# A change to a kernel

A Trainium2 kernel in raw Bass. Each change is traced through the code before it is run; then its result is given, and at the end why.

## The inputs

The reference program's inputs, by name, type and shape:

~~~text
L0_attn_x: float32 [8, 512, 128]
L0_attn_w_qkv: float32 [384, 128]
L0_attn_w_proj: float32 [128, 128]
L0_attn_b_proj: float32 [128]
L0_ffn_gamma: float32 [128]
L0_ffn_beta: float32 [128]
L0_ffn_Wg: float32 [8, 128]
L0_ffn_W1: float32 [8, 128, 512]
L0_ffn_b1: float32 [8, 512]
L0_ffn_W2: float32 [8, 512, 128]
L0_ffn_b2: float32 [8, 128]
L0_c: float32 [8, 128]
L0_wmod: float32 [128, 768]
L1_attn_Wq: float32 [128, 128]
L1_attn_bq: float32 [128]
L1_attn_Wk: float32 [128, 128]
L1_attn_bk: float32 [128]
L1_attn_Wv: float32 [128, 1024]
L1_attn_bv: float32 [1024]
L1_attn_gamma: float32 [128]
L1_attn_beta: float32 [128]
L1_ffn_gate_w: float32 [8, 128]
L1_ffn_expert_w: float32 [8, 128, 128]
L1_c: float32 [8, 128]
L1_wmod: float32 [128, 768]
~~~

## The kernel

This version passes the check below. Parts that the changes do not touch are left out, as marked.

~~~python
import concourse.bass as bass
from concourse import mybir
from contextlib import ExitStack
f32 = mybir.dt.float32
bf16 = mybir.dt.bfloat16
ALU = mybir.AluOpType
ACT = mybir.ActivationFunctionType
AX = mybir.AxisListType
P = 128
B, S, D = 8, 512, 128
PAIRS = B // 2
NT = 2 * S // P
# ... lines 13 to 15 left out
E = 8
F = 512
FC = F // P
H0, DH0 = 16, 8
H1, DH1 = 8, 16
KX = DH0 * H0 + H0
# ... lines 22 to 28 stand in the diff
    def loop(self, i, stage):
        self.base += self.n
        self.i, self.stage, self.per, self.n = i, stage, STEPS[stage], 0
    def end(self, turns):
        assert self.n == self.per, (self.stage, self.n, "steps in a turn, not", self.per)
        self.base, self.i, self.n = self.base + turns * self.per, None, 0
    def count(self, ins):
        ins.then_inc(self.sem, 1)
        self.n += 1
    def wait(self, back=0):
        if self.i is None:
            self.eng.wait_ge(self.sem, self.base + self.n - back)
        else:
            self.eng.wait_ge(self.sem, self.i * self.per + (self.base + self.n - back))
    def link(self, ins):
        self.count(ins)
        self.wait()
def build(nc, io, out):
    ctx = ExitStack()
    with ctx:
        ctx.enter_context(nc.allow_non_contiguous_dma(reason="small weights, laid out by columns once"))
        def sb(name, shape, dt=f32):
            return ctx.enter_context(nc.sbuf_tensor(name, shape, dt))
        def sem(name):
            return ctx.enter_context(nc.semaphore(name))
        X = sb("X", [P, PAIRS * NT, D])
        modb = sb("modb", [P, 2, PAIRS, 6, D])
        gbias = sb("gbias", [P, PAIRS, D])
        identf = sb("identf", [P, P])
# ... lines 58 to 63 left out
        expT = sb("expT", [P, E, D])
        wgT = sb("wgT", [P, E])
# ... lines 66 to 75 stand in the diff
        gam1 = sb("gam1", [P, 1])
        bet1 = sb("bet1", [P, 1])
        wqkv1 = sb("wqkv1", [P, 3, D])
        bqkv1 = sb("bqkv1", [P, 3, D])
        Hb = sb("Hb", [P, NT, D])
        Zb = sb("Zb", [P, NT, D])
        xT = sb("xT", [P, NT * P])
        st = sb("st", [P, NT, 6])
        mom = sb("mom", [P, NT, 2])
# ... lines 85 to 88 left out
        rstd = sb("rstd", [P, NT])
        A1 = sb("A1", [P, 16384])
        A2 = sb("A2", [P, 6144])
        PS = ctx.enter_context(nc.psum_tensor("PS", [P, 8, 512], f32))
        PSf = PS[:, :, :].rearrange("p b n -> p (b n)")
# ... lines 94 to 100 stand in the diff
        a2 = A2[:, :]
        wv_raw = a1[:, 0:8 * D].rearrange("p (o j) -> p o j", j=8)
        bv_raw = a1[:, 8 * D:16 * D].rearrange("p (o j) -> p o j", j=8)
        wmod = a1[:, 16 * D:28 * D].rearrange("p (l n) -> p l n", l=2)
# ... lines 105 to 107 left out
        def modrow(blk, pair, j):
            return modb[:, blk, pair, j, :].unsqueeze(1).broadcast_to([P, NT, D])
        def tiles(buf, pair):
            return buf[:, bass.ds(pair * NT, NT), :]
        s_silu, s_mod, s_modc, s_wT, s_wTc, s_wx = (sem(n) for n in (
            "silu_exp", "mod_in_psum", "mod_copied", "weights_transposed", "weights_copied", "weights_in_place"))
# ... lines 114 to 122 stand in the diff
                                    "qk", "v", "term1", "rest", "terms", "scores", "maxsplit", "maxT", "scoresT",
                                    "probs", "pv", "out", "outT", "x"))
        c_free = [sem(f"c_banks{k}_free") for k in range(2)]
        t_out = [sem(f"c_terms_out{k}") for k in range(2)]
        s_in = [sem(f"c_stacks_in{k}") for k in range(2)]
        m_in = [sem(f"c_max_in{k}") for k in range(2)]
        k_in = sem("c_pattern_in")
        split = [nc.dram_tensor(f"split{k}", [2, 3, P, S], bf16, kind="Internal").ap() for k in range(2)]
        d_h, d_tr, d_hT, d_lg, d_mm, d_sel, d_x, d_out = (
            sem("d_" + n) for n in ("h", "tr", "hT", "logits", "expert", "selected", "x", "out"))
        def stats_and_normalise(v, own, src, dst, turn, done=None):
            for t in range(NT):
                last = nc.vector.bn_stats(st[:, t, :], src(t))
            last.then_inc(stats_ready, 1)
            v.wait_ge(rstd_ready, turn)
            for t in range(NT):
                last = nc.vector.tensor_scalar(dst[:, t, :], src(t), mom[:, t, 0:1], rstd[:, t:t + 1],
                                               ALU.subtract, ALU.mult)
            if done is None:
                own.link(last)
            else:
                last.then_inc(done, 1)
        def moments(p, own, turn):
            tt = nc.gpsimd.tensor_tensor
            p.wait_ge(stats_ready, turn)
            own.count(tt(mom[:, :, :], st[:, :, 1:3], st[:, :, 4:6], ALU.add))
            own.link(tt(dm[:, :], st[:, :, 1], st[:, :, 4], ALU.subtract))
            own.count(tt(mom[:, :, :], mom[:, :, :], scales[:, :, :], ALU.mult))
            own.link(tt(dm[:, :], dm[:, :], half[:, :], ALU.mult))
            own.link(tt(dm[:, :], dm[:, :], dm[:, :], ALU.mult))
            own.link(tt(dm[:, :], dm[:, :], mom[:, :, 1], ALU.add))
            own.link(tt(dm[:, :], dm[:, :], epst[:, :], ALU.add))
            tt(rstd[:, :], dm[:, :], mhalf[:, :], ALU.pow).then_inc(rstd_ready, 1)
        NORMS = {"A": 1, "B": 2, "C": 2, "D": 1}
        NB = {"A": 0}
# ... lines 158 to 172 left out
        oa, o = take(a1, 2 * S, o)
        oaT, o = take(a1, 2 * S, o)
        k_e, k_r, phik, oa = (x.rearrange("p (b c d) -> p b c d", b=2, c=NC) for x in (k_e, k_r, phik, oa))
        vx = vx.rearrange("p (b c d) -> p b c d", b=2, c=NC)
# ... lines 177 to 201 stand in the diff
        kst = [w2f[:, 2048:4096].bitcast(bf16).rearrange("p (h n) -> p h n", h=H1), kst12[:, 0], kst12[:, 1]]
        terms = [m0f.bitcast(bf16)[:, 3072 * k:3072 * (k + 1)].rearrange("p (t j n) -> p t j n", t=2, j=3)
                 for k in range(2)]
        rest = w1f[:, 0:1024].rearrange("p (t n) -> p t n", t=2)
# ... lines 206 to 211 stand in the diff
        mT = sb("mT", [12, 2, S], bf16)
# ... lines 213 to 216 left out
        dm2 = sb("dm2", [P, 1])
# ... lines 218 to 223 stand in the diff
            if k < HEADS:
                ITEMS.append(("s1", k // H1, k % H1))
            if 0 <= k - LAG < HEADS:
                ITEMS.append(("s2", (k - LAG) // H1, (k - LAG) % H1))
# ... lines 228 to 433 left out
        def stage_c_tensor(pe):
# ... lines 435 to 437 left out
            for at, (kind, b, h, n, u) in enumerate(schedule()):
# ... lines 439 to 505 left out
                if kind == "fin":
                    pe.wait_ge(c_ot, 4 * (b + 1))
                    for g in range(2):
                        ps = take(g)
# ... lines 510 to 513 left out
        def transpose_tiles(pe, src, done):
            for t in range(NT):
                last = nc.tensor.transpose(bank(t // 4)[:, P * (t % 4):P * (t % 4) + P], src[:, t, :], identf[:, :])
                if t % 4 == 3:
                    last.then_inc(done, 1)
        @block.sync
        def _(eng):
            eng.dma_start(cT[:, 0, :], io["L0_c"].rearrange("b d -> d b")).then_inc(ld["c"], 16)
            eng.dma_start(cT[:, 1, :], io["L1_c"].rearrange("b d -> d b")).then_inc(ld["c"], 16)
            eng.dma_start(wmod[:, 0, :], io["L0_wmod"]).then_inc(ld["mod"], 16)
            eng.dma_start(wmod[:, 1, :], io["L1_wmod"]).then_inc(ld["mod"], 16)
            for b in range(B):
                eng.dma_start(X[QL * (b % 2):QL * (b % 2 + 1), NT * (b // 2):NT * (b // 2 + 1), :],
                              io["L0_attn_x"][b].rearrange("(h q) d -> q h d", q=QL)).then_inc(ld["x"], 16)
# ... lines 528 to 538 stand in the diff
                for bb in range(2):
                    eng.dma_start(out[2 * pair + bb].rearrange("(h q) d -> q h d", q=QL),
                                  X[QL * bb:QL * (bb + 1), NT * pair:NT * (pair + 1), :]).then_inc(d_out, 16)
            eng.wait_ge(d_out, 16 * B)
        @block.gpsimd
        def _(p):
            own = Own(p, own_p)
            nc.gpsimd.memset(identf[:, :], 0.0).then_inc(own_p, 1)
# ... lines 547 to 558 left out
            for m in (identf, identb):
                own.count(nc.gpsimd.affine_select(out=m[:, :], in_=m[:, :], compare_op=ALU.not_equal, fill=1.0,
                                                  base=0, pattern=[[-1, P]], channel_multiplier=1))
            own.count(nc.gpsimd.tensor_copy(prio[:, :], cwide[:, 0, 0, 0:E].bitcast(mybir.dt.int32)))
            for c0, cols in ((0, [[-DH0, H0], [0, DH0]]), (D, [[-DH0, H0]])):
                part = blockmask[:, c0:c0 + (D if c0 == 0 else H0)]
                own.wait()
                own.count(nc.gpsimd.affine_select(out=part, in_=part, compare_op=ALU.is_ge, fill=0.0, base=0,
                                                  pattern=cols, channel_multiplier=1))
                own.wait()
                own.count(nc.gpsimd.affine_select(out=part, in_=part, compare_op=ALU.is_ge, fill=0.0, base=DH0 - 1,
# ... lines 570 to 575 stand in the diff
                                                  fill=-1.0, base=-4 * i, pattern=[[-1, 4], [0, S]],
                                                  channel_multiplier=1))
            own.wait()
            nc.gpsimd.memset(rstd[:, :], 0.0).then_inc(consts, 1)
# ... lines 580 to 585 stand in the diff
                with p.Fori(0, PAIRS) as i:
                    own.loop(i, "P" + stage)
                    for j in range(k):
                        moments(p, own, i * k + (NB[stage] + j + 1))
                own.end(PAIRS)
        @block.scalar
        def _(a):
            a.dma_start(wqkv_raw, io["L0_attn_w_qkv"].rearrange("(t p) d -> p t d", p=P)).then_inc(ld["w0"], 16)
            a.dma_start(wproj_raw, io["L0_attn_w_proj"]).then_inc(ld["w0"], 16)
            a.dma_start(exp_raw, io["L1_ffn_expert_w"].rearrange("e f h -> f e h")).then_inc(ld["w0"], 16)
            a.dma_start(bproj[:, :], io["L0_attn_b_proj"].unsqueeze(0).broadcast_to([P, D])).then_inc(ld["bc"], 16)
# ... lines 597 to 613 left out
            with a.Fori(0, PAIRS) as i:
# ... lines 615 to 623 left out
                for bb in range(2):
                    a.wait_ge(a_kv, i * 2 + (bb + 1))
                    kv = bank(4 + 2 * bb, 2).rearrange("p (c n) -> p c n", c=NC)
                    nc.scalar.activation(k_e[:, bb], kv[:, :, 0:D], ACT.Exp)
                    nc.scalar.activation(k_r[:, bb], kv[:, :, 0:D], ACT.Relu)
                    nc.scalar.copy(vx[:, bb, :, 0:D], kv[:, :, D:2 * D]).then_inc(a_act, 1)
                for bb in range(2):
# ... lines 631 to 658 stand in the diff
                    a.wait_ge(d_tr, i * 2 + (j + 1))
                    nc.scalar.copy(xT[:, 512 * j:512 * j + 512], bank(j)).then_inc(d_hT, 1)
        @block.vector
        def _(v):
# ... lines 663 to 667 left out
            v.wait_ge(consts, 1)
# ... lines 669 to 701 left out
            for i in range(PAIRS):
# ... lines 703 to 731 left out
                nc.vector.tensor_tensor(Zb[:, :, :], bank(2, 2).rearrange("p (t d) -> p t d", t=NT),
# ... lines 733 to 802 stand in the diff
                own.loop(i, "D")
                xt = tiles(X, i)
                g = gw
                stats_and_normalise(v, own, lambda t: X[:, i * NT + t, :], Zb, i + (NB["D"] + 1))
                own.link(nc.vector.tensor_tensor(Zb[:, :, :], Zb[:, :, :], modrow(1, i, 4), ALU.mult))
                nc.vector.tensor_tensor(Hb[:, :, :], Zb[:, :, :], modrow(1, i, 3), ALU.add).then_inc(d_h, 1)
                v.wait_ge(d_h, i + 1)
                v.wait_ge(d_lg, i + 1)
                lg = bank(2)[:, 0:NT * E].rearrange("p (t e) -> p t e", t=NT)
# ... lines 812 to 814 left out
                own.link(nc.vector.tensor_reduce(g["m1"], g["w"], axis=AX.X, op=ALU.max))
                own.link(nc.vector.tensor_tensor(g["oh1"], g["w"], over_experts(g["m1"]), ALU.is_equal))
# ... lines 817 to 833 left out
        def _(pe):
# ... lines 835 to 855 left out
            for i in range(PAIRS):
# ... lines 857 to 889 left out
                for t in range(NT):
                    last = nc.tensor.matmul(bank(2 + t // 4)[:, D * (t % 4):D * (t % 4) + D], oaT[:, P * t:P * t + P], wprojT,
# ... lines 892 to 953 stand in the diff
                transpose_tiles(pe, Hb, d_tr)
# ... lines 955 to 976 left out
    arrays, io = {}, {}
# ... lines 978 to 980 left out
        io[name] = nc.dram_tensor(f"in_{name}_dram", a.shape, _mybir.dt.from_np(a.dtype), kind="ExternalInput").ap()
# ... lines 982 to 985 left out
~~~

## The check

Each version is built for the chip and then run in the instruction-level simulator with its race detector on. The run must end, and the outputs must be finite and agree with the reference within bounds. A version can fail by a data race, a semaphore race, a deadlock, NaN or inf, wrong values, a read of memory that it has not written, or a refusal by the build. The simulator fills memory that was never written with NaN and refuses most reads of bytes that still belong to an earlier tile.

## Change 1, to the kernel above

~~~diff
--- before.py
+++ after.py
@@ -22,7 +22,11 @@
 KS = 6 * DH1
 KM = KS + 12
 LAG = 6
-STEPS = {"D": 72, "PA": 7, "PB": 14, "PD": 7}
+TILES = 2 * NT + E - 1
+TG = (TILES + 3) // 4
+WR = 4
+WROW = F + FC * D + FC
+STEPS = {"D": 72, "PA": 7, "PD": 7}
 class Own:
     def __init__(self, eng, sem):
         self.eng, self.sem, self.base, self.n, self.i, self.per = eng, sem, 0, 0, None, 0
@@ -66,10 +70,7 @@
         gateT = sb("gateT", [P, E])
         cT = sb("cT", [P, 2, B])
         cs = sb("cs", [P, 2, B])
-        W1 = sb("W1", [P, E, F])
-        W2 = sb("W2", [P, E, FC, D])
-        b1c = sb("b1c", [P, E, FC])
-        b2r = sb("b2r", [E, D])
+        wbuf = sb("wbuf", [P, 8192])
         bproj = sb("bproj", [P, D])
         gam0 = sb("gam0", [P, 1])
         bet0 = sb("bet0", [P, 1])
@@ -94,7 +95,7 @@
         def bank(b, n=1):
             return PSf[:, 512 * b:512 * (b + n)]
         own_v, own_p, own_a = sem("own_v"), sem("own_p"), sem("own_a")
-        ld = {k: sem("ld_" + k) for k in ("c", "mod", "x", "w0", "wg", "moe", "w1", "v", "bc", "d")}
+        ld = {k: sem("ld_" + k) for k in ("c", "mod", "x", "w0", "wg", "w1", "v", "bc", "d", "wd")}
         consts = sem("consts")
         stats_ready, rstd_ready = sem("stats_ready"), sem("rstd_ready")
         a1 = A1[:, :]
@@ -114,9 +115,16 @@
         a_h, a_tr, a_hT, a_q, a_kv, a_act, a_phi, a_kvx, a_kvb, a_num, a_o, a_oT, a_oTs, a_pr, a_ga = (
             sem("a_" + n) for n in ("h", "tr", "hT", "q", "kv", "act", "phi", "kvx", "kvb", "num", "o", "oT", "oTs",
                                     "proj", "gated"))
-        b_z, b_tr, b_xT, b_lg, b_l, b_e, b_g, b_gT, b_gTs, b_b2, b_mm, b_ge, b_y, b_ac, b_ac0 = (
-            sem("b_" + n) for n in ("z", "tr", "xT", "logits", "shifted", "exp", "gates", "gT", "gTs",
-                                    "b2", "hidden", "gelu", "y", "acc", "acc_begun"))
+        (b_n2, b_h, b_z, b_tr, b_lg, b_l, b_e, b_mask, b_rank, b_et, b_pos, b_xt, b_xe, b_mm, b_ge, b_y, b_ye, b_cb,
+         ga_in, zx) = (
+            sem("b_" + n) for n in ("first_norm", "modulated", "z", "tr", "logits", "shifted", "exp", "mask", "ranks",
+                                    "tile_experts", "slots", "slots_turned", "slots_scaled", "hidden", "gelu", "y", "y_read",
+                                    "combined", "gathered", "slots_zeroed"))
+        b_free = [sem(f"b_banks{k}_free") for k in range(2)]
+        sc_out = [sem(f"b_scattered{k}") for k in range(2)]
+        ys_out = [sem(f"b_y_stored{k}") for k in range(2)]
+        x_in = [sem(f"b_slots_in{k}") for k in range(3)]
+        w_in = [sem(f"b_weights_in{k}") for k in range(4)]
         (c_ready, c_n2, c_h, c_z, c_tr, c_bq, c_bqs, c_wq, c_qk, c_v, c_t1, c_rest, c_T, c_s1, c_mx, c_mt, c_s2, c_p,
          c_pv, c_ot, c_fT, c_x) = (
             sem("c_" + n) for n in ("ready", "first_norm", "modulated", "z", "tr", "bias_turned", "bias", "wq_in_place",
@@ -177,25 +185,49 @@
         kvb = kvb.rearrange("p (b n) -> p b n", b=2)
         rden = rden.rearrange("p (b c h) -> p b c h", b=2, c=NC)
         xTb = xT[:, :].rearrange("p (b n) -> p b n", b=2)
-        hid = a1[:, 0:2 * FC * 512].rearrange("p (r f n) -> p r f n", r=2, f=FC)
-        acc = a1[:, 4096:4096 + NT * D].rearrange("p (t d) -> p t d", t=NT)
-        gb_ = 4096 + NT * D
+        hs = a1[:, 0:1024].rearrange("p (r f n) -> p r f n", r=2, f=FC)
+        xq = a1[:, 1024:2048].rearrange("p (r n) -> p r n", r=2)
+        ys = a1[:, 2048:3072].rearrange("p (r t d) -> p r t d", r=2, d=D)
+        xg = a1[:, 3072:3072 + 24 * D].rearrange("p (t d) -> p t d", d=D)
+        yt = a1[:, 6144:8192].rearrange("p (k t d) -> p k t d", k=2, d=D)
+        gb_ = 9728
         gw = {}
-        for k in ("l", "p", "w", "oh1", "oh2", "p2", "g"):
+        for k in ("l", "p", "w", "oh1", "oh2", "p2"):
             gw[k] = a1[:, gb_:gb_ + NT * E].rearrange("p (t e) -> p t e", t=NT)
             gb_ += NT * E
-        for k in ("m", "s", "t1", "t2", "m1", "den", "rd", "c1", "c2"):
+        for k in ("m", "s", "t1", "t2", "m1", "den", "rd"):
             gw[k] = a1[:, gb_:gb_ + NT]
             gb_ += NT
-        gates = [gw["g"], a1[:, 13312:13312 + NT * E].rearrange("p (t e) -> p t e", t=NT)]
-        xTs = [xT[:, :], a1[:, 12288:12288 + NT * P]]
-        gTs = a1[0:E, gb_:gb_ + NT * P]
+        def small(n, *shape):
+            nonlocal gb_
+            gb_ += n
+            names = "abc"[:len(shape)]
+            x = a1[:, gb_ - n:gb_]
+            return x.rearrange("p (%s) -> p %s" % (" ".join(names), " ".join(names)), **dict(zip(names, shape))) \
+                if len(shape) > 1 else x
+        mask = small((NT + 1) * E, NT + 1, E)
+        cc = small(4 * NT, 2, 2, NT)
+        sq, pm = small(E * E, E, E), small(NT * E, NT, E)
+        tl, st8, en = small(E), small(E), small(E)
+        ex, ef = small(TILES * (E - 1), TILES, E - 1), small(TILES)
+        posf = small(2 * NT, 2, NT)
+        posi = [small(2 * NT, 2, NT).bitcast(mybir.dt.int32) for _ in range(2)]
+        et = [small(TILES).bitcast(mybir.dt.int32) for _ in range(2)]
+        hb = [Hb[:, :, :], small(NT * D, NT, D)]
+        z2 = [small(NT * D, NT, D) for _ in range(2)]
+        wst = wbuf[:, 0:WR * WROW].rearrange("p (r n) -> p r n", r=WR)
+        upper, ones = small(P), small(P)
+        before, thr = small(E * E, E, E), small(24)
+        b2s = small(WR * D, WR, D)
+        assert gb_ <= 16384
+        wd = nc.dram_tensor("experts_by_row", [E, P, WROW], f32, kind="Internal").ap()
+        xs = [nc.dram_tensor(f"slots_in{k}", [TILES * P, D], f32, kind="Internal").ap() for k in range(2)]
+        yd = [nc.dram_tensor(f"slots_out{k}", [TILES * P, D], f32, kind="Internal").ap() for k in range(2)]
         probs = a1.rearrange("p (r h c n) -> p r h c n", r=2, h=4, c=NC)
         def over_experts(x):
             return x.unsqueeze(2).broadcast_to([P, NT, E])
         prio_b = prio[:, :].unsqueeze(1).broadcast_to([P, NT, E])
-        w1f = W1[:, :, :].rearrange("p e f -> p (e f)")
-        w2f = W2[:, :, :, :].rearrange("p e c d -> p (e c d)")
+        w1f, w2f = wbuf[:, 0:4096], wbuf[:, 4096:8192]
         m0f = modb[:, 0].rearrange("p r j d -> p (r j d)")
         kst12 = sb("kst12", [P, 2, H1, S], bf16)
         qst = [a2.bitcast(bf16)[:, H1 * S * k:H1 * S * (k + 1)].rearrange("p (h n) -> p h n", h=H1) for k in range(3)]
@@ -206,6 +238,7 @@
         vv = w1f[:, 1024:4096].rearrange("p (b c h k) -> p b c h k", b=3, c=NC, h=H1)
         OT = w2f[:, 0:2048].rearrange("p (g r b q) -> p g r b q", g=2, r=8, b=2)
         Fb = wa[:, :, :]
+        zero = kst12[:, 1, 0, 0:2 * D].bitcast(f32)
         mxs = sb("mxs", [P, 2, NC, 4])
         mxr = sb("mxr", [P, NC, 4])
         mxt = sb("mxt", [P, 2, NC, 12], bf16)
@@ -218,6 +251,292 @@
         rd1 = bqkv1[:, 0, 0:64].rearrange("p (g r h) -> p g r h", g=2, r=8)
         def psb(b):
             return bank(b).bitcast(bf16)
+        ITEMS_B = []
+        def route(i, kinds):
+            ITEMS_B.extend((kind, i, 0) for kind in kinds)
+        route(0, ("n1", "n2", "n3", "n4", "tr", "lg", "rank", "sc", "xl"))
+        ITEMS_B.append(("xt", 0, 0))
+        AT = {1: ("n1",), 4: ("n2",), 7: ("n3",), 9: ("n4",), 11: ("tr",), 13: ("lg",), 16: ("rank",), 18: ("sc",),
+              20: ("xl",)}
+        for i in range(PAIRS + 1):
+            for T in range(TILES):
+                if i < PAIRS:
+                    ITEMS_B.append(("e", i, T))
+                    if T % 4 == 2 and T // 4 + 1 < TG:
+                        ITEMS_B.append(("xt", i, T // 4 + 1))
+                    if i + 1 < PAIRS and T == TILES - 1:
+                        ITEMS_B.append(("xt", i + 1, 0))
+                if i and T == 2:
+                    ITEMS_B.append(("ga", i - 1, 0))
+                if i and T == 6:
+                    ITEMS_B.append(("cb", i - 1, 0))
+                if i + 1 < PAIRS:
+                    route(i + 1, AT.get(T, ()))
+        TURN_B = {"n1": 1, "n2": 1, "n3": 2, "n4": 2}
+        RING_B = ("tr", "lg", "rank")
+        use_b, u = {}, 0
+        for item in ITEMS_B:
+            use_b[item] = u
+            u += item[0] in RING_B
+        def pair_b(u):
+            return bank(2 * (u % 2), 2)
+        def b_emptied(eng, kind, i):
+            u = use_b[kind, i, 0]
+            eng.wait_ge(b_free[u % 2], u // 2 + 1)
+        def group_end(T):
+            return T % 4 == 3 or T == TILES - 1
+        def stage_b_sync(eng):
+            regs = {}
+            def weights(n):
+                i, T = divmod(n, TILES)
+                if T == 0:
+                    eng.wait_ge(b_et, i + 1)
+                if n >= WR:
+                    eng.wait_ge(b_y, n - WR + 1)
+                e = eng.value_load(et[i % 2][0:1, T:T + 1], min_val=0, max_val=E - 1)
+                eng.dma_start(wst[:, n % WR, :], wd[bass.ds(e, 1)].rearrange("e p n -> p (e n)")).then_inc(w_in[n % WR], 16)
+                eng.dma_start(b2s[0:1, n % WR, :], io["L0_ffn_b2"][bass.ds(e, 1)]).then_inc(w_in[n % WR], 16)
+            eng.wait_ge(ld["wd"], 16 * (1 + FC + FC))
+            for kind, i, T in ITEMS_B:
+                n, q = TILES * i + T, TG * i + T // 4
+                if kind == "xl":
+                    if i == 0:
+                        for k in range(WR - 1):
+                            weights(k)
+                    eng.wait_ge(sc_out[i % 2], 256 * (i // 2 + 1))
+                    for j in range(3):
+                        lo, hi = 8 * j, min(8 * j + 8, TILES)
+                        if i:
+                            eng.wait_ge(b_xt, TG * (i - 1) + 2 * j + 2)
+                        eng.dma_start(xg[:, lo:hi, :], xs[i % 2][P * lo:P * hi].rearrange("(t p) d -> p t d", p=P))\
+                            .then_inc(x_in[j], 16)
+                if kind == "e":
+                    if n + WR - 1 < TILES * PAIRS:
+                        weights(n + WR - 1)
+                    if T >= 2 and group_end(T - 2) or T == TILES - 1:
+                        for k in [T - 2] * group_end(T - 2) + [T] * (T == TILES - 1):
+                            q = TG * i + k // 4
+                            lo, hi = P * (k // 4 * 4), P * (k + 1)
+                            eng.wait_ge(b_ye, q + 1)
+                            eng.dma_start(yd[i % 2][lo:hi].rearrange("(t p) d -> p t d", p=P),
+                                          ys[:, q % 2, 0:(hi - lo) // P, :]).then_inc(ys_out[q % 2], 16)
+        def stage_b_gpsimd(p, own):
+            turn = NB["B"]
+            for kind, i, T in ITEMS_B:
+                if kind == "n1" or kind == "n3":
+                    moments(p, own, NB["B"] + 2 * i + TURN_B[kind])
+                if kind == "n2":
+                    p.wait_ge(b_n2, i + 1)
+                    own.link(nc.gpsimd.tensor_tensor(Zb[:, :, :], Zb[:, :, :], modrow(0, i, 4), ALU.mult))
+                    nc.gpsimd.tensor_tensor(hb[i % 2], Zb[:, :, :], modrow(0, i, 3), ALU.add).then_inc(b_h, 1)
+                if kind == "sc":
+                    p.wait_ge(b_pos, i + 1)
+                    p.wait_ge(b_z, i + 1)
+                    if i == 0:
+                        p.wait_ge(zx, 32)
+                    for k in range(2):
+                        for t in range(NT):
+                            nc.gpsimd.indirect_dma_start(
+                                xs[i % 2], bass.IndirectOffsetOnAxis(ap=posi[i % 2][:, k, t:t + 1], axis=0),
+                                z2[i % 2][:, t, :], None).then_inc(sc_out[i % 2], 16)
+                if kind == "ga":
+                    for k in range(2):
+                        p.wait_ge(ys_out[k], 16 * 3 * (i + 1))
+                    if i:
+                        p.wait_ge(b_cb, i)
+                    for k in range(2):
+                        for t in range(NT):
+                            nc.gpsimd.indirect_dma_start(
+                                yt[:, k, t, :], None, yd[i % 2],
+                                bass.IndirectOffsetOnAxis(ap=posi[i % 2][:, k, t:t + 1], axis=0)).then_inc(ga_in, 16)
+        def stage_b_scalar(a):
+            for kind, i, T in ITEMS_B:
+                n, q, u = TILES * i + T, TG * i + T // 4, use_b[kind, i, T]
+                if kind == "tr":
+                    a.wait_ge(b_tr, i + 1)
+                    for j in range(2):
+                        last = nc.scalar.activation(xT[:, 512 * j:512 * j + 512], pair_b(u)[:, 512 * j:512 * j + 512],
+                                                    ACT.Identity, bias=bet0[:, :], scale=gam0[:, :])
+                    last.then_inc(b_free[u % 2], 1)
+                if kind == "lg":
+                    a.wait_ge(b_l, i + 1)
+                    nc.scalar.activation(gw["p"], gw["l"], ACT.Exp).then_inc(b_e, 1)
+                if kind == "xt":
+                    q = TG * i + T
+                    w = P * min(4, TILES - 4 * T)
+                    a.wait_ge(b_xt, q + 1)
+                    if q >= 2:
+                        a.wait_ge(b_mm, TILES * ((q - 2) // TG) + min(4 * ((q - 2) % TG) + 4, TILES))
+                    nc.scalar.activation(xq[:, q % 2, 0:w], bank(4)[:, 0:w], ACT.Identity, bias=bet0[:, :],
+                                         scale=gam0[:, :]).then_inc(b_xe, 1)
+                if kind == "e":
+                    a.wait_ge(b_mm, n + 1)
+                    if n >= 2:
+                        a.wait_ge(b_y, n - 1)
+                    for fc in range(FC):
+                        last = nc.scalar.activation(hs[:, n % 2, fc, :], bank(5 + n % 2)[:, P * fc:P * fc + P],
+                                                    ACT.Gelu_apprx_tanh, bias=wst[:, n % WR, 2 * F + fc:2 * F + fc + 1])
+                    last.then_inc(b_ge, 1)
+                    for k in [T - 1] * (T > 0 and group_end(T - 1)) + [T] * (T == TILES - 1):
+                        q = TG * i + k // 4
+                        w = P * (k % 4 + 1)
+                        a.wait_ge(b_y, TILES * i + k + 1)
+                        if q >= 2:
+                            a.wait_ge(ys_out[q % 2], 16 * (q // 2))
+                        nc.scalar.copy(ys[:, q % 2, 0:k % 4 + 1, :], bank(7)[:, 0:w].rearrange("p (t d) -> p t d", d=D))\
+                            .then_inc(b_ye, 1)
+        def stage_b_vector(v, own):
+            for kind, i, T in ITEMS_B:
+                u = use_b[kind, i, T]
+                h, z, g = hb[i % 2], z2[i % 2], gw
+                if kind == "n1":
+                    for t in range(NT):
+                        last = nc.vector.bn_stats(st[:, t, :], X[:, i * NT + t, :])
+                    last.then_inc(stats_ready, 1)
+                if kind == "n2":
+                    v.wait_ge(rstd_ready, NB["B"] + 2 * i + 1)
+                    if i:
+                        v.wait_ge(b_h, i)
+                    for t in range(NT):
+                        last = nc.vector.tensor_scalar(Zb[:, t, :], X[:, i * NT + t, :], mom[:, t, 0:1],
+                                                       rstd[:, t:t + 1], ALU.subtract, ALU.mult)
+                    last.then_inc(b_n2, 1)
+                if kind == "n3":
+                    v.wait_ge(b_h, i + 1)
+                    for t in range(NT):
+                        last = nc.vector.bn_stats(st[:, t, :], h[:, t, :])
+                    last.then_inc(stats_ready, 1)
+                if kind == "n4":
+                    v.wait_ge(rstd_ready, NB["B"] + 2 * i + 2)
+                    if i >= 2:
+                        v.wait_ge(sc_out[i % 2], 256 * (i // 2))
+                    for t in range(NT):
+                        last = nc.vector.tensor_scalar(z[:, t, :], h[:, t, :], mom[:, t, 0:1],
+                                                       rstd[:, t:t + 1], ALU.subtract, ALU.mult)
+                    last.then_inc(b_z, 1)
+                if kind == "lg":
+                    v.wait_ge(b_lg, i + 1)
+                    lg = pair_b(u)[:, 0:NT * E].rearrange("p (t e) -> p t e", t=NT)
+                    own.link(nc.vector.tensor_reduce(g["m"], lg, axis=AX.X, op=ALU.max))
+                    nc.vector.tensor_tensor(g["l"], lg, over_experts(g["m"]), ALU.subtract).then_inc(b_l, 1)
+                    v.wait_ge(b_e, i + 1)
+                    own.link(nc.vector.tensor_reduce(g["s"], g["p"], axis=AX.X, op=ALU.add))
+                    own.link(nc.vector.reciprocal(g["s"], g["s"]))
+                    own.link(nc.vector.tensor_tensor(g["p"], g["p"], over_experts(g["s"]), ALU.mult))
+                    def first_of_largest(p, t, oh):
+                        own.link(nc.vector.tensor_reduce(g[t], g[p], axis=AX.X, op=ALU.max))
+                        own.link(nc.vector.tensor_tensor(g["w"], g[p], over_experts(g[t]), ALU.is_ge))
+                        own.link(nc.vector.tensor_tensor(g["w"], g["w"], prio_b, ALU.mult))
+                        own.link(nc.vector.tensor_reduce(g["m1"], g["w"], axis=AX.X, op=ALU.max))
+                        own.link(nc.vector.tensor_tensor(g[oh], g["w"], over_experts(g["m1"]), ALU.is_equal))
+                    first_of_largest("p", "t1", "oh1")
+                    own.link(nc.vector.scalar_tensor_tensor(out=g["p2"], in0=g["oh1"], scalar=-4.0, in1=g["p"],
+                                                            op0=ALU.mult, op1=ALU.add))
+                    first_of_largest("p2", "t2", "oh2")
+                    nc.vector.tensor_tensor(mask[:, 0:NT, :], g["oh1"], g["oh2"], ALU.add).then_inc(b_mask, 1)
+                    own.link(nc.vector.scalar_tensor_tensor(out=g["den"], in0=g["t1"], scalar=1e-9, in1=g["t2"],
+                                                            op0=ALU.add, op1=ALU.add))
+                    own.link(nc.vector.reciprocal(g["rd"], g["den"]))
+                    own.count(nc.vector.tensor_tensor(cc[:, i % 2, 0, :], g["t1"], g["rd"], ALU.mult))
+                    own.link(nc.vector.tensor_tensor(cc[:, i % 2, 1, :], g["t2"], g["rd"], ALU.mult))
+                if kind == "rank":
+                    v.wait_ge(b_rank, i + 1)
+                    R = pair_b(u)[:, 0:(NT + 1) * E].rearrange("p (t e) -> p t e", e=E)
+                    own.link(nc.vector.tensor_tensor(sq[:, :, :], R[:, NT, :].unsqueeze(2).broadcast_to([P, E, 8]),
+                                                     thr[:, 0:8].unsqueeze(1).broadcast_to([P, E, 8]), ALU.is_gt))
+                    own.link(nc.vector.tensor_reduce(tl[:, :], sq[:, :, :], axis=AX.X, op=ALU.add))
+                    own.link(nc.vector.tensor_tensor(sq[:, :, :], tl[:, :].unsqueeze(1).broadcast_to([P, E, E]),
+                                                     before, ALU.mult))
+                    own.link(nc.vector.tensor_reduce(st8[:, :], sq[:, :, :], axis=AX.X, op=ALU.add))
+                    nc.vector.tensor_tensor(pm[:, :, :], R[:, 0:NT, :], st8[:, :].unsqueeze(1).broadcast_to([P, NT, E]),
+                                            ALU.add).then_inc(b_free[u % 2], 1)
+                    own.link(nc.vector.scalar_tensor_tensor(out=en[:, :], in0=tl[:, :], scalar=float(P), in1=st8[:, :],
+                                                            op0=ALU.mult, op1=ALU.add))
+                    own.link(nc.vector.tensor_tensor(
+                        ex[:, :, :], thr[:, 0:TILES].unsqueeze(2).broadcast_to([P, TILES, E - 1]),
+                        en[:, 0:E - 1].unsqueeze(1).broadcast_to([P, TILES, E - 1]), ALU.is_ge))
+                    own.link(nc.vector.tensor_reduce(ef[:, :], ex[:, :, :], axis=AX.X, op=ALU.add))
+                    if i >= 2:
+                        v.wait_ge(w_in[(TILES * (i - 1) - 1) % WR], 32 * ((TILES * (i - 1) - 1) // WR + 1))
+                    nc.vector.tensor_copy(et[i % 2], ef[:, :]).then_inc(b_et, 1)
+                    v.wait_ge(b_free[u % 2], u // 2 + 1)
+                    for k, oh in enumerate(("oh1", "oh2")):
+                        own.link(nc.vector.tensor_tensor(g["w"], pm[:, :, :], g[oh], ALU.mult))
+                        own.link(nc.vector.tensor_reduce(posf[:, k, :], g["w"], axis=AX.X, op=ALU.add))
+                    if i >= 2:
+                        v.wait_ge(ga_in, 256 * (i - 1))
+                    nc.vector.tensor_copy(posi[i % 2], posf[:, :, :]).then_inc(b_pos, 1)
+                if kind == "cb":
+                    xt = tiles(X, i)
+                    v.wait_ge(ga_in, 256 * (i + 1))
+                    for t in range(NT):
+                        own.count(nc.vector.scalar_tensor_tensor(out=yt[:, 0, t, :], in0=yt[:, 0, t, :],
+                                                                 scalar=cc[:, i % 2, 0, t:t + 1], in1=h[:, t, :],
+                                                                 op0=ALU.mult, op1=ALU.add))
+                    for t in range(NT):
+                        own.wait(NT - 1)
+                        own.count(nc.vector.scalar_tensor_tensor(out=yt[:, 0, t, :], in0=yt[:, 1, t, :],
+                                                                 scalar=cc[:, i % 2, 1, t:t + 1], in1=yt[:, 0, t, :],
+                                                                 op0=ALU.mult, op1=ALU.add))
+                    own.wait()
+                    own.link(nc.vector.tensor_tensor(yt[:, 0], yt[:, 0], modrow(0, i, 5), ALU.mult))
+                    nc.vector.tensor_tensor(xt, xt, yt[:, 0], ALU.add).then_inc(b_cb, 1)
+                    v.wait_ge(b_cb, i + 1)
+        def stage_b_tensor(pe):
+            for kind, i, T in ITEMS_B:
+                n, q, u = TILES * i + T, TG * i + T // 4, use_b[kind, i, T]
+                ps = pair_b(u)
+                if kind in RING_B and u >= 2:
+                    pe.wait_ge(b_free[u % 2], u // 2)
+                if kind == "tr":
+                    pe.wait_ge(b_z, i + 1)
+                    for t in range(NT):
+                        last = nc.tensor.transpose(ps[:, P * t:P * t + P], z2[i % 2][:, t, :], identf[:, :])
+                    last.then_inc(b_tr, 1)
+                if kind == "lg":
+                    b_emptied(pe, "tr", i)
+                    for t in range(NT):
+                        last = nc.tensor.matmul(ps[:, E * t:E * t + E], xT[:, P * t:P * t + P], wgT[:, :],
+                                                start=True, stop=True)
+                    last.then_inc(b_lg, 1)
+                if kind == "rank":
+                    pe.wait_ge(b_mask, i + 1)
+                    nc.tensor.matmul(ps[:, 0:(NT + 1) * E], upper, mask[:, :, :].rearrange("p t e -> p (t e)"),
+                                     start=True, stop=False)
+                    for t in range(NT):
+                        last = nc.tensor.matmul(
+                            ps[:, E * (t + 1):E * (NT + 1)].rearrange("p (t e) -> p t e", e=E), ones,
+                            mask[:, t, :].unsqueeze(1).broadcast_to([P, NT - t, E]), start=False, stop=(t == NT - 1))
+                    last.then_inc(b_rank, 1)
+                if kind == "xt":
+                    q = TG * i + T
+                    if T % 2 == 0:
+                        pe.wait_ge(x_in[T // 2], 16 * (i + 1))
+                    if q:
+                        pe.wait_ge(b_xe, q)
+                    for t in range(min(4, TILES - 4 * T)):
+                        last = nc.tensor.transpose(bank(4)[:, P * t:P * t + P], xg[:, 4 * T + t, :], identf[:, :])
+                    last.then_inc(b_xt, 1)
+                if kind == "e":
+                    if T % 4 == 0:
+                        pe.wait_ge(b_xe, q + 1)
+                    pe.wait_ge(w_in[n % WR], 32 * (n // WR + 1))
+                    if n >= 2:
+                        pe.wait_ge(b_ge, n - 1)
+                    for fc in range(FC):
+                        last = nc.tensor.matmul(bank(5 + n % 2)[:, P * fc:P * fc + P], wst[:, n % WR, P * fc:P * fc + P],
+                                                xq[:, q % 2, P * (T % 4):P * (T % 4) + P], start=True, stop=True)
+                    last.then_inc(b_mm, 1)
+                    for k in [T - 1] * (T > 0) + [T] * (T == TILES - 1):
+                        m, y = TILES * i + k, bank(7)[:, P * (k % 4):P * (k % 4) + P]
+                        if k % 4 == 0 and TG * i + k // 4:
+                            pe.wait_ge(b_ye, TG * i + k // 4)
+                        pe.wait_ge(b_ge, m + 1)
+                        nc.tensor.matmul(y, ones[0:1, :], b2s[0:1, m % WR, :], start=True, stop=False)
+                        for fc in range(FC):
+                            last = nc.tensor.matmul(y, hs[:, m % 2, fc, :], wst[:, m % WR, F + D * fc:F + D * fc + D],
+                                                    start=False, stop=(fc == FC - 1))
+                        last.then_inc(b_y, 1)
         HEADS, GROUPS = B * H1, 2 * B
         ITEMS = [(kind, 0, 0) for kind in ("n1", "n2", "n3", "n4", "tr", "p1")]
         for k in range(4 * GROUPS + 11 + LAG):
@@ -528,11 +847,17 @@
             eng.dma_start(a1[:, 8 * D:16 * D], io["L1_attn_bv"].unsqueeze(0).broadcast_to([P, 8 * D]))\
                .then_inc(ld["v"], 16)
             eng.dma_start(a1[:, 0:8 * D], io["L1_attn_Wv"]).then_inc(ld["v"], 16)
-            eng.dma_start(W1[:, :, :], io["L0_ffn_W1"].rearrange("e d f -> d e f")).then_inc(ld["moe"], 16)
-            eng.dma_start(W2[:, :, :, :], io["L0_ffn_W2"].rearrange("e (c p) d -> p e c d", p=P))\
-               .then_inc(ld["moe"], 16)
-            eng.dma_start(b2r[:, :], io["L0_ffn_b2"]).then_inc(ld["moe"], 16)
-            eng.dma_start(b1c[:, :, :], io["L0_ffn_b1"].rearrange("e (c p) -> p e c", p=P)).then_inc(ld["moe"], 16)
+            eng.dma_start(wd[:, :, 0:F], io["L0_ffn_W1"]).then_inc(ld["wd"], 16)
+            for c in range(FC):
+                eng.dma_start(wd[:, :, F + D * c:F + D * c + D], io["L0_ffn_W2"][:, P * c:P * c + P, :])\
+                   .then_inc(ld["wd"], 16)
+                eng.dma_start(wd[:, :, F + FC * D + c:F + FC * D + c + 1],
+                              io["L0_ffn_b1"][:, P * c:P * c + P].unsqueeze(2)).then_inc(ld["wd"], 16)
+            eng.wait_ge(consts, 1)
+            for k in range(2):
+                eng.dma_start(xs[k].rearrange("(t p) d -> p t d", p=P),
+                              zero[:, :].unsqueeze(1).broadcast_to([P, TILES, D])).then_inc(zx, 16)
+            stage_b_sync(eng)
             stage_c_sync(eng)
             for pair in range(PAIRS):
                 eng.wait_ge(d_x, pair + 1)
@@ -570,6 +895,17 @@
                                                   pattern=[[-s, n] for s, n in cols], channel_multiplier=-1))
             own.wait()
             own.count(nc.gpsimd.memset(kpat, 0.0))
+            own.count(nc.gpsimd.memset(zero, 0.0))
+            own.count(nc.gpsimd.memset(ones, 1.0))
+            own.count(nc.gpsimd.memset(upper, 1.0))
+            own.count(nc.gpsimd.memset(before, float(P)))
+            own.count(nc.gpsimd.iota(thr.bitcast(mybir.dt.int32), [[P, 24]], base=0, channel_multiplier=0))
+            own.wait()
+            own.count(nc.gpsimd.affine_select(out=upper, in_=upper, compare_op=ALU.is_gt, fill=0.0, base=0,
+                                              pattern=[[1, P]], channel_multiplier=-1))
+            own.count(nc.gpsimd.affine_select(out=before, in_=before, compare_op=ALU.is_gt, fill=0.0,
+                                              base=0, pattern=[[1, E], [-1, E]], channel_multiplier=0))
+            own.count(nc.gpsimd.tensor_copy(thr, thr.bitcast(mybir.dt.int32)))
             for i in range(3):
                 own.wait()
                 own.count(nc.gpsimd.affine_select(out=kpat, in_=kpat, compare_op=ALU.not_equal,
@@ -580,6 +916,9 @@
             p.wait_ge(consts, 1)
             for stage in "ABCD":
                 k = NORMS[stage]
+                if stage == "B":
+                    stage_b_gpsimd(p, own)
+                    continue
                 if stage == "C":
                     stage_c_gpsimd(p, own)
                     continue
@@ -631,28 +970,7 @@
                     a.wait_ge(a_oT, i * 2 + (bb + 1))
                     nc.scalar.copy(oaT.rearrange("p (t b q) -> p b t q", b=2, t=NT)[:, bb],
                                    bank(bb).rearrange("p (t q) -> p t q", t=NT)).then_inc(a_oTs, 1)
-            def scale_b(i):
-                for j in range(2):
-                    a.wait_ge(b_tr, i * 2 + (j + 1))
-                    nc.scalar.activation(xTs[i % 2][:, 512 * j:512 * j + 512], bank(j), ACT.Identity,
-                                         bias=bet0[:, :], scale=gam0[:, :]).then_inc(b_xT, 1)
-            def exp_b(i):
-                a.wait_ge(b_l, i + 1)
-                nc.scalar.activation(gw["p"], gw["l"], ACT.Exp).then_inc(b_e, 1)
-            scale_b(0)
-            exp_b(0)
-            for i in range(PAIRS):
-                for n in range(2 * E):
-                    if i + 1 < PAIRS and n == 8:
-                        scale_b(i + 1)
-                    if i + 1 < PAIRS and n == 12:
-                        exp_b(i + 1)
-                    for fc in range(FC):
-                        a.wait_ge(b_mm, i * 64 + (4 * n + fc + 1))
-                        if fc == 0 and n >= 2:
-                            a.wait_ge(b_y, i * 16 + (n - 1))
-                        nc.scalar.activation(hid[:, n % 2, fc, :], bank(4 + fc), ACT.Gelu_apprx_tanh,
-                                             bias=b1c[:, n % E, fc:fc + 1]).then_inc(b_ge, 1)
+            stage_b_scalar(a)
             stage_c_scalar(a)
             with a.Fori(0, PAIRS) as i:
                 for j in range(2):
@@ -733,70 +1051,8 @@
                                         modrow(0, i, 2), ALU.mult).then_inc(a_ga, 1)
                 v.wait_ge(a_ga, i + 1)
                 own.link(nc.vector.tensor_tensor(xt, xt, Zb[:, :, :], ALU.add))
-            def norms_b(i):
-                xt = tiles(X, i)
-                stats_and_normalise(v, own, lambda t: X[:, i * NT + t, :], Zb, i * 2 + (NB["B"] + 1))
-                own.link(nc.vector.tensor_tensor(Zb[:, :, :], Zb[:, :, :], modrow(0, i, 4), ALU.mult))
-                own.link(nc.vector.tensor_tensor(Hb[:, :, :], Zb[:, :, :], modrow(0, i, 3), ALU.add))
-                own.link(nc.vector.tensor_tensor(Zb[:, :, :], Hb[:, :, :], modrow(0, i, 5), ALU.mult))
-                own.link(nc.vector.tensor_tensor(xt, xt, Zb[:, :, :], ALU.add))
-                stats_and_normalise(v, own, lambda t: Hb[:, t, :], Zb, i * 2 + (NB["B"] + 2), b_z)
-            def gates_b(i):
-                g = dict(gw, g=gates[i % 2])
-                v.wait_ge(b_lg, i + 1)
-                lg = bank(0)[:, 0:NT * E].rearrange("p (t e) -> p t e", t=NT)
-                own.link(nc.vector.tensor_reduce(g["m"], lg, axis=AX.X, op=ALU.max))
-                nc.vector.tensor_tensor(g["l"], lg, over_experts(g["m"]), ALU.subtract).then_inc(b_l, 1)
-                v.wait_ge(b_e, i + 1)
-                own.link(nc.vector.tensor_reduce(g["s"], g["p"], axis=AX.X, op=ALU.add))
-                own.link(nc.vector.reciprocal(g["s"], g["s"]))
-                own.link(nc.vector.tensor_tensor(g["p"], g["p"], over_experts(g["s"]), ALU.mult))
-                def first_of_largest(p, t, oh):
-                    own.link(nc.vector.tensor_reduce(g[t], g[p], axis=AX.X, op=ALU.max))
-                    own.link(nc.vector.tensor_tensor(g["w"], g[p], over_experts(g[t]), ALU.is_ge))
-                    own.link(nc.vector.tensor_tensor(g["w"], g["w"], prio_b, ALU.mult))
-                    own.link(nc.vector.tensor_reduce(g["m1"], g["w"], axis=AX.X, op=ALU.max))
-                    own.link(nc.vector.tensor_tensor(g[oh], g["w"], over_experts(g["m1"]), ALU.is_equal))
-                first_of_largest("p", "t1", "oh1")
-                own.link(nc.vector.scalar_tensor_tensor(out=g["p2"], in0=g["oh1"], scalar=-4.0, in1=g["p"],
-                                                        op0=ALU.mult, op1=ALU.add))
-                first_of_largest("p2", "t2", "oh2")
-                own.link(nc.vector.scalar_tensor_tensor(out=g["den"], in0=g["t1"], scalar=1e-9, in1=g["t2"],
-                                                        op0=ALU.add, op1=ALU.add))
-                own.link(nc.vector.reciprocal(g["rd"], g["den"]))
-                own.count(nc.vector.tensor_tensor(g["c1"], g["t1"], g["rd"], ALU.mult))
-                own.link(nc.vector.tensor_tensor(g["c2"], g["t2"], g["rd"], ALU.mult))
-                own.count(nc.vector.tensor_tensor(g["oh1"], g["oh1"], over_experts(g["c1"]), ALU.mult))
-                own.link(nc.vector.tensor_tensor(g["oh2"], g["oh2"], over_experts(g["c2"]), ALU.mult))
-                nc.vector.tensor_tensor(g["g"], g["oh1"], g["oh2"], ALU.add).then_inc(b_g, 1)
-            def turned_b(i):
-                v.wait_ge(b_gT, i + 1)
-                nc.vector.tensor_copy(gTs, bank(0, 2)[0:E, :]).then_inc(b_gTs, 1)
-            norms_b(0)
-            gates_b(0)
-            turned_b(0)
-            for i in range(PAIRS):
-                xt = tiles(X, i)
-                v.wait_ge(b_b2, i + 1)
-                nc.vector.tensor_copy(acc, bank(0, 2).rearrange("p (t d) -> p t d", t=NT)).then_inc(b_ac0, 1)
-                v.wait_ge(b_ac0, i + 1)
-                for n in range(2 * E):
-                    if i + 1 < PAIRS and n == 3:
-                        norms_b(i + 1)
-                    if i + 1 < PAIRS and n == 10:
-                        gates_b(i + 1)
-                    if i + 1 < PAIRS and n == 15:
-                        turned_b(i + 1)
-                    v.wait_ge(b_y, i * 16 + (n + 1))
-                    for t in range(4):
-                        tt = 4 * (n // E) + t
-                        last = nc.vector.scalar_tensor_tensor(
-                            out=acc[:, tt, :], in0=bank(2 + n % 2)[:, D * t:D * t + D],
-                            scalar=gates[i % 2][:, tt, n % E:n % E + 1], in1=acc[:, tt, :], op0=ALU.mult, op1=ALU.add)
-                    last.then_inc(b_ac, 1)
-                    v.wait_ge(b_ac, i * 16 + (n + 1))
-                own.link(nc.vector.tensor_tensor(acc, acc, modrow(0, i, 5), ALU.mult))
-                own.link(nc.vector.tensor_tensor(xt, xt, acc, ALU.add))
+            own.link(nc.vector.memset(mask[:, NT, :], 0.0))
+            stage_b_vector(v, own)
             stage_c_vector(v, own)
             v.wait_ge(c_x, PAIRS)
             with v.Fori(0, PAIRS) as i:
@@ -892,62 +1148,7 @@
                                             start=True, stop=True)
                 last.then_inc(a_pr, 1)
             pe.wait_ge(ld["wg"], 96)
-            pe.wait_ge(ld["moe"], 64)
-            def tokens_b(i):
-                pe.wait_ge(b_z, i + 1)
-                if i:
-                    pe.wait_ge(b_ac0, i)
-                transpose_tiles(pe, Zb, b_tr)
-            def logits_b(i):
-                pe.wait_ge(b_xT, i * 2 + 2)
-                for t in range(NT):
-                    last = nc.tensor.matmul(bank(0)[:, E * t:E * t + E], xTs[i % 2][:, P * t:P * t + P], wgT[:, :],
-                                            start=True, stop=True)
-                last.then_inc(b_lg, 1)
-            def gates_t(i):
-                pe.wait_ge(b_g, i + 1)
-                for t in range(NT):
-                    last = nc.tensor.transpose(bank(0, 2)[0:E, P * t:P * t + P], gates[i % 2][:, t, :], identf[:, :])
-                last.then_inc(b_gT, 1)
-            def bias_b(i):
-                pe.wait_ge(b_gTs, i + 1)
-                for t in range(NT):
-                    last = nc.tensor.matmul(bank(0, 2)[:, D * t:D * t + D], gTs[:, P * t:P * t + P], b2r[:, :],
-                                            start=True, stop=True)
-                last.then_inc(b_b2, 1)
-            tokens_b(0)
-            logits_b(0)
-            gates_t(0)
-            bias_b(0)
-            for i in range(PAIRS):
-                def hidden(n):
-                    for fc in range(FC):
-                        if n:
-                            pe.wait_ge(b_ge, i * 64 + (4 * (n - 1) + fc + 1))
-                        nc.tensor.matmul(bank(4 + fc), W1[:, n % E, P * fc:P * fc + P],
-                                         xTs[i % 2][:, 512 * (n // E):512 * (n // E) + 512], start=True, stop=True)\
-                            .then_inc(b_mm, 1)
-                def second(n):
-                    pe.wait_ge(b_ge, i * 64 + 4 * (n + 1))
-                    if i * 16 + n >= 2:
-                        pe.wait_ge(b_ac, i * 16 + (n - 1))
-                    for t in range(4):
-                        for fc in range(FC):
-                            last = nc.tensor.matmul(bank(2 + n % 2)[:, D * t:D * t + D],
-                                                    hid[:, n % 2, fc, P * t:P * t + P], W2[:, n % E, fc, :],
-                                                    start=(fc == 0), stop=(fc == FC - 1))
-                    last.then_inc(b_y, 1)
-                for n in range(2 * E):
-                    hidden(n)
-                    if n:
-                        second(n - 1)
-                    if i + 1 < PAIRS:
-                        for at, part in ((8, tokens_b), (10, logits_b), (14, gates_t)):
-                            if n == at:
-                                part(i + 1)
-                second(2 * E - 1)
-                if i + 1 < PAIRS:
-                    bias_b(i + 1)
+            stage_b_tensor(pe)
             stage_c_tensor(pe)
             with pe.Fori(0, PAIRS) as i:
                 pe.wait_ge(d_h, i + 1)
~~~

### Trace

1. Hunks in order.
- Constants: `TILES = 2 * NT + E - 1`; with NT = 2*512/128 = 8 this is 23. `TG` = 6, `WR` = 4, `WROW` = 512+512+4 = 1028. "PB" leaves `STEPS`.
- `W1`, `W2`, `b1c`, `b2r` are replaced by `wbuf` [P, 8192].
- `ld` loses "moe" and gains "wd". Stage B semaphores are renewed, with `b_free`, `sc_out`, `ys_out`, `x_in`, `w_in` arrays.
- A1 is cut anew: `hs`, `xq`, `ys`, `xg`, `yt`, then small tiles from column 9728, among them `hb`, `z2`, `upper`, `ones`, `before`, `thr`, `b2s`. DRAM scratch `wd`, `xs`, `yd` is added.
- `zero` is a view of `kst12`.
- `ITEMS_B` and five per-engine stage B bodies are added, using PSUM banks 0-3 as a ring, 4, 5/6 and 7.
- Sync fills `wd` and zeroes `xs`; GpSimd builds constants; the old stage B bodies go from scalar, vector and tensor.

2. Space. Old: 16 KiB + 16 KiB + 128 B + 512 B per partition; new `wbuf` 32 KiB. It shrinks. In A1: 9728 + 384 + 56 = 10168; mask 10240; cc 10272; sq 10336; pm 10400; three of 8, 10424; ex 10585; ef 10608; posf 10624; posi 10656; et 10702; hb[1] 11726; z2 13774; upper and ones 14030; before 14094; thr 14118; b2s 14630. The assert `gb_ <= 16384` holds. `yt` ends at 8192 and `xg` at 6144, so none overlap.

3. Are `upper`, `ones`, `before`, `thr` (columns 13774 to 14118) still intact after stage A, which also takes from A1? The extents of the stage A `take` calls are left out, as is the place of `kpat` beside `zero`. Neither is decided here.

4. Step counters. GpSimd ends stage A with `own.end(PAIRS)`, so `self.i` is None; `moments` in stage B waits on absolute `base + n`. Turns are `NB["B"] + 2 * i + TURN_B[kind]`, 1 for n1 and 2 for n3; vector waits `+1` at n2 and `+2` at n4. They match, so dropping "PB" is sound.

5. Weights. `weights(n)` issues two DMAs on `w_in[n % 4]`, 32 per use; tensor waits `32 * (n // WR + 1)`. Reuse of a slot waits `b_y >= n - 3`, meaning tile n-4 is finished. For n = 4 that is b_y 1; for n = 91 it is b_y 88, tile 87 done. The bias column read by the Gelu precedes that `b_y` through `b_ge`. Full counts are awaited, which the Trainium skill's DMA page requires. Closed.

6. Slots in. `sc_out[i % 2]` gains 16 DMAs * 16 = 256 per pair, awaited as `256 * (i // 2 + 1)`. `xl` for pair 1 chunk j waits b_xt 2j+2, the groups 2j and 2j+1 of pair 0 that read those `xg` tiles. Does scatter(2) overwrite `xs[0]` before xl(0) reads it? Scatter(2) follows b_pos 3, which follows `ga_in` 256 on vector, which follows all of pair 0's stores and hence its loads. Closed.

7. PSUM. Bank 4: tensor waits `b_xe >= q` before group q. Banks 5/6: `b_ge >= n - 1`. Bank 7: `b_ye` at every fourth tile, and scalar copies only after the group's last `b_y`. Each y group begins with `start=True` after the previous group has closed, so the bank-wide clearing of written-bits harms no open sum. Ring: `b_free[u % 2] >= u // 2`. In "rank" the first matmul covers all 72 columns, so the later ones accumulate. Closed.

8. Stores and gather. `ys_out[k]` gains 3 stores per pair, and `ga` waits 48*(i+1) on each. Can q=6 add to `ys_out[0]` before q=4 lands? Scalar waits `16 * (q // 2)` = 48 before refilling `ys`, so no.

9. Deadlock on the first turns. Scalar's copy for k=3 runs in item T=4 and needs b_y 4; tensor does second(3) in the same item T=4, before anything needing b_ye 1 (item T=5). Sync at item n needs b_y n, issued in tensor's item n, whose weights were issued earlier. No cycle.

10. `hb` has two buffers: `hb = [Hb[:, :, :], small(NT * D, NT, D)]`. Writer on GpSimd, kind n2: `tensor_tensor(hb[i % 2], Zb..., modrow(0, i, 3), ALU.add).then_inc(b_h, 1)`. Readers on vector: n3, n4 and also "cb", with `in1=h[:, t, :]`, `h = hb[i % 2]`. When is a slot reused, against its last reader? Run the list with loop i = 0: T=4 routes n2 of pair 1, which writes hb[1]; no cb yet. Loop i = 1: T=1 gives n1 of pair 2; T=2 gives ("ga", 0); T=4 gives ("n2", 2), writing hb[0]; T=6 gives ("cb", 0), reading hb[0].

11. What holds GpSimd at ("n2", 2)? Only `p.wait_ge(b_n2, i + 1)` = 3, which vector raises at its own ("n2", 2), ahead of its ("cb", 0) in the same list. The preceding ga(0) waits `ys_out` and skips `b_cb` since `if i:` is false for i = 0. Vector's n2(2) waits `rstd_ready` and `b_h` 2, neither about cb. So nothing orders the write of hb[0] after the read in cb(0).

12. Does anything order it the other way? At ("cb", 0) vector waits `ga_in` 256. Those are completions of gathers issued before n2(2), so they do not follow the write either. Vector's next wait on `b_h` 3 is at ("n3", 2), T=7, after cb. The GpSimd write of Hb and the vector read of Hb are therefore unordered in both directions. In list order the write even comes first, so cb(0) would tend to add pair 2's modulated rows to pair 0. The engines are independent processors, by the Trainium skill's big-picture page, so list position gives no order across them.

13. The pattern repeats: in loop 2, n2(3) writes hb[1] at T=4 and cb(1) reads it at T=6. Other double buffers: `z2[0]` is guarded by sc_out at n4; `cc[0]` is rewritten at lg(2), T=13, on vector after cb(0) at T=6; `posi` waits `ga_in`; `et` waits `w_in`. Only `hb` lacks a guard.

14. Weighing. No build refusal, deadlock or semaphore ambiguity shows in the printed lines. The unordered pair on `hb` exists on every schedule, and the race detector meets it as the simulator runs pair 2's n2 against pair 0's combine; wrong values would only appear when outputs are compared later. The forecast is a data race on Hb.

Verdict before the run: it fails with a data race (chance of passing: 4 in 100).

### Result

The version deadlocked.

~~~text
DeadlockException: Deadlock detected!
simulate(): machine quiescent with 19 timeline(s) still parked — deadlock:
  core 0 I-2332: parked on SemWait { wait: SyncWait { sync_type: semaphore, id: 147, ant_name: Some("b_slots"), wait_mode: sem_ge_imm, wait_value: Some(2), wait_reg: None }, receive_overhead_ns: 8 }
  core 0 I-3141: parked on SemWait { wait: SyncWait { sync_type: semaphore, id: 140, ant_name: Some("b_tr"), wait_mode: sem_ge_imm, wait_value: Some(2), wait_reg: None }, receive_overhead_ns: 8 }
  core 0 I-386: parked on SemWait { wait: SyncWait { sync_type: semaphore, id: 152, ant_name: Some("b_y"), wait_mode: sem_ge_imm, wait_value: Some(12), wait_reg: None }, receive_overhead_ns: 0 }
  core 0 I-4902: parked on SemWait { wait: SyncWait { sync_type: semaphore, id: 141, ant_name: Some("b_logits"), wait_mode: sem_ge_imm, wait_value: Some(2), wait_reg: None }, receive_overhead_ns: 7 }
[cut]
~~~

## Trying a fix

GpSimd is parked at ("sc", 1) on `b_slots` 2, scalar at ("tr", 1) on `b_tr` 2, vector at ("lg", 1) on `b_logits` 2, and sync on `b_y` 12 for tile 15. Tensor's line is likely in the cut part. Pair 0 uses the ring at u = 0 (tr), 1 (lg) and 2 (rank), so ("tr", 1) has u = 3 and waits `b_free[1]` 1, the release of use 1. Change 1's vector "lg" raises only `b_l` after reading the logits, so that release never comes; step 7 closed the ring wrongly. The subtract must raise `b_free[u % 2]`, and scalar can await it through `b_emptied`, keeping one increment per instruction. The same missing-release slip stands on `hb`, found in steps 10 to 13: n2 must await `b_cb` of pair i - 2.

~~~diff
--- before.py
+++ after.py
@@ -328,4 +328,6 @@
                 if kind == "n2":
                     p.wait_ge(b_n2, i + 1)
+                    if i >= 2:
+                        p.wait_ge(b_cb, i - 1)
                     own.link(nc.gpsimd.tensor_tensor(Zb[:, :, :], Zb[:, :, :], modrow(0, i, 4), ALU.mult))
                     nc.gpsimd.tensor_tensor(hb[i % 2], Zb[:, :, :], modrow(0, i, 3), ALU.add).then_inc(b_h, 1)
@@ -360,5 +362,5 @@
                     last.then_inc(b_free[u % 2], 1)
                 if kind == "lg":
-                    a.wait_ge(b_l, i + 1)
+                    b_emptied(a, kind, i)
                     nc.scalar.activation(gw["p"], gw["l"], ACT.Exp).then_inc(b_e, 1)
                 if kind == "xt":
@@ -419,5 +421,5 @@
                     lg = pair_b(u)[:, 0:NT * E].rearrange("p (t e) -> p t e", t=NT)
                     own.link(nc.vector.tensor_reduce(g["m"], lg, axis=AX.X, op=ALU.max))
-                    nc.vector.tensor_tensor(g["l"], lg, over_experts(g["m"]), ALU.subtract).then_inc(b_l, 1)
+                    nc.vector.tensor_tensor(g["l"], lg, over_experts(g["m"]), ALU.subtract).then_inc(b_free[u % 2], 1)
                     v.wait_ge(b_e, i + 1)
                     own.link(nc.vector.tensor_reduce(g["s"], g["p"], axis=AX.X, op=ALU.add))
~~~

Each ring use now gives exactly one release, and a later one of the same parity follows tensor's wait for the earlier, so counts stay unambiguous. The new wait at ("n2", 2) needs cb(0), which needs only ga(0), already issued, and vector work before its `b_h` 3 wait; no cycle appears. No space or semaphore is added. The remaining risk is a fault in later turns or stage C that the deadlock hid, partly in left-out lines. Chance of passing: 83 in 100.

The patched version passed the check.

The pass confirms that the missing ring release was the deadlock's cause. The `hb` guard follows from the code; no run tested either hunk alone, and the patched version was not run on a chip. The patch cures both faults. They are not the same slip, as the text before the patch has it: the ring lacked a release, while for `hb` the release `b_cb` was already raised and only the wait for it was missing. `p.wait_ge(b_cb, i - 1)` stands ahead of the `Zb` multiply, which does not need it; between the two GpSimd operations it would still guard the write of `hb`. `b_l` is left unused.

## Why change 1 failed

The deciding rule is the code's own count: `pe.wait_ge(b_free[u % 2], u // 2)` is sound only if every kind in `RING_B` raises its slot's semaphore once, after its last read of the banks. Before the change there was no such ring: `tokens_b` waited for `b_ac0`, which vector raised after its last read of banks 0 and 1 for the previous pair. A chip would hang too: the Trainium skill's page on hangs lists unsatisfiable semaphore waits.

For `hb` the rule is that a rewrite on another engine has to follow the slot's last reader. Before the change vector both wrote and read `Hb`, with `own.link` after the write, and added its share to X at once, so no later combine read it.

The trace in hindsight. Step 7 went wrong: "Ring: `b_free[u % 2] >= u // 2`", then "Closed". It recorded the wait and assumed that every ring user releases its banks. Listing the increments beside the kinds in `RING_B` would have shown the gap.

Step 9 found "No cycle" after tracing only the first turns of pair 0, and step 14's "No build refusal, deadlock" inherits that.

The unordered access to `hb[0]` in steps 10 to 12 follows from the printed code, but step 14's claim that the race detector meets it is false for this version: the run stops at ("tr", 1, 0), before pair 2's "n2". No run reached the race. In the patched version `p.wait_ge(b_cb, i - 1)` makes pair 2's write wait for pair 0's combine.

To carry over. When a change shares a ring of banks among several kinds of user under one wait formula, list the increment that each kind makes and compare the running count with the wait at each reuse of a slot, until every kind has been the slot's previous user. The first reuse alone is not enough: here tensor first needs the release of "rank" at u = 2 when it comes to u = 4, the second reuse of its slot.
